# A change to a kernel

A Trainium2 kernel in raw Bass. Each change is traced through the code before it is run; then its result is given, and at the end why.

## The inputs

From the reference program:

~~~python
kernel_name = 'mk_gnn_preln_d1_gnn_r8_e1dc40'
_drawn_inputs = setup_inputs
def setup_inputs(seed: int=0):
    np.random.seed(seed)
    _w = jnp.asarray
    def _rec_inputs():
        import jax
        import jax.numpy as jnp
        _gk = jax.random.key(seed)
        x = -0.000202 + 1 * jax.random.normal(jax.random.fold_in(_gk, 1), (12500, 128), jnp.float32)
        src = jax.random.randint(jax.random.fold_in(_gk, 2), (200000,), 0, 12500, jnp.int32)
        dst = jax.random.randint(jax.random.fold_in(_gk, 3), (200000,), 0, 12500, jnp.int32)
        _o = jnp.argsort(dst, stable=True)
        src = src[_o]
        dst = dst[_o]
        edge_attr_128 = -8.16379e-05 + 0.999858 * jax.random.normal(jax.random.fold_in(_gk, 12), (200000, 128), jnp.float32)
        edge_weight = jax.random.uniform(jax.random.fold_in(_gk, 13), (200000,), jnp.float32, 0.0, 0.999998)
        return (x, src, dst, edge_attr_128, edge_weight)
    x, src, dst, edge_attr_128, edge_weight = _rec_inputs()
    def _L0_gnn_setup():
        import jax, jax.numpy as jnp
        import numpy as np
        N_NODES = 6250
        N_EDGES = 100000
        D = 128
        EPS = 1e-12
        key = jax.random.key(seed)
        ks = jax.random.split(key, 12)
        s = 1.0 / np.sqrt(D)
        return {'node_features': jax.random.normal(ks[0], (N_NODES, D), jnp.float32), 'edge_features': jax.random.normal(ks[1], (N_EDGES, D), jnp.float32), 'src': jax.random.randint(ks[2], (N_EDGES,), 0, N_NODES, jnp.int32), 'dst': jax.random.randint(ks[3], (N_EDGES,), 0, N_NODES, jnp.int32), 'edge_weight_raw': jax.random.uniform(ks[4], (N_EDGES,), jnp.float32), 'W_pool': jax.random.normal(ks[5], (D, D), jnp.float32) * s, 'b_pool': jnp.zeros((D,), jnp.float32), 'W1_self': jax.random.normal(ks[6], (D, D), jnp.float32) * s, 'W1_neigh': jax.random.normal(ks[7], (D, D), jnp.float32) * s, 'b1': jnp.zeros((D,), jnp.float32), 'W2_self': jax.random.normal(ks[8], (D, D), jnp.float32) * s, 'W2_neigh': jax.random.normal(ks[9], (D, D), jnp.float32) * s, 'b2': jnp.zeros((D,), jnp.float32)}
    _L0_gnn_all = _L0_gnn_setup()
    _L0_gnn_in = {k: v for k, v in _L0_gnn_all.items() if k in ('W_pool', 'b_pool', 'W1_self', 'W1_neigh', 'b1', 'W2_self', 'W2_neigh', 'b2')}
    del _L0_gnn_all
    return {'x': x, 'src': src, 'dst': dst, 'edge_attr_128': edge_attr_128, 'edge_weight': edge_weight, 'L0_gnn_W_pool': _L0_gnn_in['W_pool'], 'L0_gnn_b_pool': _L0_gnn_in['b_pool'], 'L0_gnn_W1_self': _L0_gnn_in['W1_self'], 'L0_gnn_W1_neigh': _L0_gnn_in['W1_neigh'], 'L0_gnn_b1': _L0_gnn_in['b1'], 'L0_gnn_W2_self': _L0_gnn_in['W2_self'], 'L0_gnn_W2_neigh': _L0_gnn_in['W2_neigh'], 'L0_gnn_b2': _L0_gnn_in['b2']}
def setup_inputs(seed=0):
    import zlib
    import numpy as np
    out = dict(_drawn_inputs(seed))
    spreads = {'L0_gnn_b_pool': (0.0, 0.8), 'L0_gnn_b1': (0.0, 0.8), 'L0_gnn_b2': (0.0, 0.1)}
    factors = {'edge_weight': 8.0, 'L0_gnn_W_pool': 8.0, 'L0_gnn_W1_neigh': 8.0, 'L0_gnn_W2_neigh': 8.0}
    for name, (base, spread) in spreads.items():
        noise = np.random.default_rng([zlib.crc32(name.encode()), seed]).standard_normal(out[name].shape)
        drawn = base * np.exp(spread * noise) if base else spread * noise
        out[name] = jnp.asarray(drawn.astype(out[name].dtype))
    for name, factor in factors.items():
        out[name] = (out[name] * factor).astype(out[name].dtype)
    return out
~~~

## The kernel

This version passes the check below. Parts that the changes do not touch are left out, as marked.

~~~python
from contextlib import ExitStack
import concourse.bass as bass
from concourse import mybir
P = 128
D = 128
N = 12500
E = 200000
NT = 98
NP = NT * P
TS = 1563
EP = TS * P
T = 16
NB = (TS + T - 1) // T
GT = 4
NGR = (NT + GT - 1) // GT
NG = 16
NX = 16
NS = 3
RW = D + 1
NRS = 3
K = 88
LOADS = [1, 1, 2, 4, 5, 6, 6]
NGX = NGR + K // GT
# ... lines 24 to 41 stand in the diff
def through(phase, t):
    return phase * TS + min(t // 4 * 4 + 4, TS)
def ends_group(t):
    return t % 4 == 3 or t == TS - 1
def quad_mul(u):
    return through(QUADS[u][0], quad_steps(u)[-1])
PICKS = {(phase, t + j * n // NJ): [] for phase, t, n in QUADS for j in range(NJ)}
for u, (phase, t, n) in enumerate(QUADS):
    for j in range(NJ):
        PICKS[phase, t + j * n // NJ].append((u, j))
# ... lines 52 to 60 stand in the diff
PAT = {(QUADS[u][0], t): (u, i) for u in range(QN) for i, t in enumerate(quad_steps(u))}
RL = 16
NGS = 2
RATE = 2.25
STEPS = (SEQ, range(TS))
def row_step(phase, m):
    b = (STEPS[phase][int(P * (m + 1) / RATE)] + 8 + T - 1) // T
    return [t for t in range(T * b + 11, T * b + 7, -1) if phase or t not in XAT][0]
ROWA = [(phase, row_step(phase, m)) for phase in range(2) for m in range((25, 26)[phase])]
NRA = [len([1 for ph, t in ROWA if ph == phase]) for phase in range(2)]
AAT = {pt: m for m, pt in enumerate(ROWA)}
NGP = 2
RLP = 32
PACE = [[28 if phase == 0 and 7 <= b < 37 else 36 for b in range(NB)] for phase in range(2)]
DUE = [[sum(pace[:b]) for b in range(NB + 1)] for pace in PACE]
def sync_step(phase, m):
    b = min(b for b in range(NB + 1) if DUE[phase][b] >= P * (m + 1)) + 1
    return [t for t in range(T * b + 8, T * b + 12) if (phase, t) not in AAT and (phase or t not in XAT)][0]
NRP = [len([b for b in range(NB - 2) if DUE[phase][b] // P < DUE[phase][b + 1] // P]) for phase in range(2)]
ROWS_SP = [(phase, sync_step(phase, m)) for phase in range(2) for m in range(NRP[phase])]
PAIR = {pt: m for m, pt in enumerate(ROWS_SP)}
ORDER = [{t: n for n, t in enumerate(steps)} for steps in STEPS]
assert all(t < TS and pt not in PAT for pt in ROWA + ROWS_SP for t in pt[1:])
FETCHED = set(ROWA) | set(ROWS_SP)
GORD = [(0, t) for t in SEQ if (0, t) not in PAT and (0, t) not in FETCHED] + \
    [(1, t) for t in range(TS) if (1, t) not in PAT and (1, t) not in FETCHED]
SLOT = {pt: n for n, pt in enumerate(GORD)}
AT = {t: n for n, t in enumerate(SEQ)}
H0 = 3
HE = 92
HS = 29
def slot_of(phase, t):
    return SLOT.get((phase, t))
def column(t):
    return XAT[t] if t in XAT else K + AT[t]
LAST = 8
BIG = 2.0 ** 126
NEG = -1.0e38
TINY = 1e-12
LOW = 2.0 ** 12
HIGH = 2.0 ** 14
ALU = mybir.AluOpType
ACT = mybir.ActivationFunctionType
F32 = mybir.dt.float32
BF16 = mybir.dt.bfloat16
F16 = mybir.dt.float16
# ... lines 107 to 112 stand in the diff
    return range(g * GT, min(g * GT + GT, NT))
def steps_of(b):
    return range(b * T, min(b * T + T, TS))
def hist_of(b):
    early = 2 * (HS - H0)
    if b < HS:
        return [k for k in (2 * (b - H0), 2 * (b - H0) + 1) if k >= 0]
    return [k for k in range(early, NB) if HS + (k - early) * (HE - HS) // (NB - early) == b]
AHEAD = 16
OWN_FIRST, OWN_EACH = 120, 57
OWN = {OWN_FIRST + OWN_EACH * g: g for g in range(NGR + 1)}
assert max(OWN) + AHEAD < TS and OWN_FIRST > SPL + AHEAD
def own_groups(b):
    return [g for g in range(3 * b, 3 * b + 3) if 0 <= g < NGR]
def own_load_block(g):
    return (OWN_FIRST + OWN_EACH * g - AHEAD) // T - 2
def own_store_block(g):
    return (OWN_FIRST + OWN_EACH * (g + 1)) // T + 1
def build(nc, x, src, srcq, srcr, dstx, ew, w_pool, b_pool, w1s, w1n, b1, w2s, w2n, b2, out):
# ... lines 132 to 138 left out
    with ExitStack() as ctx:
        def sb(name, shape, dt=F32):
            return ctx.enter_context(nc.sbuf_tensor(name, shape, dt))
        def ps(name, shape, dt=F32):
            return ctx.enter_context(nc.psum_tensor(name, shape, dt))
        def sem(name):
            return ctx.enter_context(nc.semaphore(name))
# ... lines 146 to 173 left out
        at = [0]
# ... lines 175 to 180 left out
            v = U[:, at[0] - n:at[0]]
            return v.rearrange("p (a b c) -> p a b c", b=shape[1], c=shape[2])
        NR = part(NRS, GT, RW)
        NTT = part(2, GT, P)
        RST = part(3, GT, D)
        X = part(3, GT, D)
        assert at[0] + (NHOT[1] - 5) * 4 * P <= K * D and (16 + 4 * NHOT[0]) * P <= K * D
        HOT = [[U[:, a:a + 4 * P].bitcast(F16) for a in range(16 * P, (16 + 4 * NHOT[0]) * P, 4 * P)],
               [CP[:, a:a + 4 * P].bitcast(F16) for a in range(16 * P, 36 * P, 4 * P)] +
               [U[:, a:a + 4 * P].bitcast(F16) for a in range(at[0], at[0] + (NHOT[1] - 5) * 4 * P, 4 * P)]]
        ends = CP[:, 12 * P:36 * P]
        EH = ends[:, 0:4 * P].bitcast(BF16).rearrange("p (k n) -> p k n", k=2)
        EONE = ends[:, 4 * P:6 * P].bitcast(BF16)
        EBIG = ends[:, 6 * P:7 * P].bitcast(BF16).rearrange("p (k n) -> p k n", k=2)
        EPART = ends[:, 7 * P:7 * P + 3 * P // 2].bitcast(BF16).rearrange("p (k n) -> p k n", k=3)
        ECOL = ends[:, 9 * P:13 * P]
        EIOTA = ends[:, 13 * P:17 * P].bitcast(I32)
        ECARRY = ends[:, 13 * P:21 * P].rearrange("p (k n) -> p k n", k=2)
# ... lines 199 to 204 stand in the diff
        QB = first[:, 8 * P:12 * P].bitcast(BF16)
        second = S[:, 1, :, :].rearrange("p t d -> p (t d)")
        wsq, bsq, wscale = second[:, 4 * P:5 * P], second[:, 5 * P:6 * P], second[:, 6 * P:7 * P]
        F = sb("F", [P, 3, GT, D])
        CX = sb("CX", [P, P + 1])
        W = sb("W", [P, 5, D])
        BO = [sb(f"BO{i}", [P, D]) for i in range(2)]
        ident = sb("ident", [P, P])
        upper = sb("upper", [P, P])
        ones = sb("ones", [P, P])
        nxi = sb("nxi", [P, 2], I32)
        nx = sb("nx", [P, 1])
        CN = sb("CN", [P, NGR])
        ac = sb("ac", [P, 1])
        eqf = sb("eqf", [P, 1])
        dg = S[:, NS - 1, :, :].rearrange("p t d -> p (t d)")[:, TS:TS + 2 * P].rearrange("p (k n) -> p k n", k=2)
        abc = sb("abc", [P, P])
        cbc = sb("cbc", [P, P])
# ... lines 223 to 246 left out
        pT = [ps(f"pT{i}", [P, GT, P]) for i in range(2)]
# ... lines 248 to 309 left out
        s_sc = sem("s_sc")
        s_mt = sem("s_mt")
        s_nt = sem("s_nt")
        s_mm = sem("s_mm")
        s_rst = sem("s_rst")
        s_nsq = sem("s_nsq")
        s_rn = sem("s_rn")
        s_hn = sem("s_hn")
        s_hend = sem("s_hend")
        s_hst = [sem(f"s_hst{i}") for i in range(3)]
        s_qt = sem("s_qt")
        s_qh = sem("s_qh")
        s_qp = sem("s_qp")
        s_qc = sem("s_qc")
        s_x2 = [sem(f"s_xx{i}") for i in range(3)]
        s_y = sem("s_y")
        s_si = [sem(f"s_si{i}") for i in range(2)]
        s_o2 = sem("s_o2")
# ... lines 328 to 333 stand in the diff
        s_sp = sem("s_sp")
        s_sd = [sem(f"s_sd{i}") for i in range(2)]
        s_ring = [sem(f"s_ring{i}") for i in range(3)]
        s_os = [sem(f"s_os{i}") for i in range(3)]
        s_ost = [sem(f"s_ost{i}") for i in range(3)]
        def rows(tab, g):
            n = len(tiles_of(g))
            return tab[g * GT * P:(g * GT + n) * P, :].rearrange("(j p) d -> p j d", p=P)
        def uses(slot, n, of):
            return len(range(slot, of, n))
        def all_done(eng, sems, of, times=1):
            for i, s in enumerate(sems):
                eng.wait_ge(s, 16 * uses(i, len(sems), of) * times)
        def arrived(eng, sems, i, of=0, times=1):
            n = len(sems)
            eng.wait_ge(sems[i % n], 16 * (times * uses(i % n, n, of) + i // n + 1))
        iota2 = pC[:, :].bitcast(BF16).rearrange("p (n t) -> p n t", t=8)
        def bank(g):
            return g % 2 if g < NGR else 0
        def part_of(g, k):
            r = tiles_of(g)
# ... lines 355 to 362 stand in the diff
        def scaled(t):
            return (pT, pM)[t // 4 % 2][1][:, t % 4, :]
        def picked(phase):
            return pM[0][:, :, :].rearrange("p a b -> p (a b)"), (pR[0], pC)[phase][:, :]
        def sources(phase):
            return (pR[1], pH)[phase][:, :]
        def raw(g):
            if g >= NGR:
                return XR[:, (g - NGR) * GT:(g - NGR + 1) * GT, :]
            return A[:, g * GT:g * GT + len(tiles_of(g)), :]
        def in_quad(bank, n):
            return bank[:, 0:n * P].rearrange("p (k n) -> p k n", k=n)
        def run_end(g):
            n = len(tiles_of(g))
            return pR[g % 2][:, 0:n * P]
        def turned(g):
            return F[:, g % 3, :, :] if g >= NGR else raw(g)
        def projected(g):
            return raw(g) if g >= NGR else F[:, g % 3, 0:len(tiles_of(g)), :]
        def raw_arrived(eng, g):
            if g >= NGR:
                for i in range((g - NGR) * GT, (g - NGR + 1) * GT):
                    arrived(eng, s_xg, i)
            else:
                eng.wait_ge(s_x[max(i for i in range(len(LOADS)) if sum(LOADS[:i]) <= g)], 16)
# ... lines 388 to 390 left out
        def _(sp):
# ... lines 392 to 395 left out
            for i, n in enumerate(LOADS):
# ... lines 397 to 408 left out
            for i, b in enumerate((b1, b2)):
                sp.dma_start(BO[i][:, :], b.rearrange("(a d) -> a d", a=1).to_broadcast([P, D])).then_inc(s_b, 16)
            for i, w in enumerate((w1s, w1n, w2s, w2n)):
# ... lines 412 to 449 left out
            def fetch_rows(phase, b):
                for q in range(DUE[phase][b], min(DUE[phase][b + 1], P * NRP[phase])):
                    k, p = phase * NRP[0] + q // P, q % P
                    if p == 0 and k >= NGP:
                        ph, before = ROWS_SP[k - NGP]
                        sp.wait_ge(s_mul, ph * TS + before + 1)
# ... lines 456 to 471 left out
            def load_sources(u):
                phase = QUADS[u][0]
# ... lines 474 to 481 left out
            def store_own1(g):
# ... lines 483 to 485 left out
                sp.dma_start(rows(own1tab, g), raw(g)).then_inc(s_os[g % 3], 16)
            def load_feat(g):
# ... lines 488 to 490 left out
                sp.dma_start(raw(g), rows(feat, g)).then_inc(s_ring[g % 3], 16)
# ... lines 492 to 522 left out
        def _(pool):
            pool.memset(ident[:, :], 0.0).then_inc(s_cst, 1)
# ... lines 525 to 529 left out
            pool.affine_select(out=ident[:, :], in_=ident[:, :], compare_op=ALU.not_equal, fill=1.0,
# ... lines 531 to 536 left out
            def edge_phase(phase):
                table = (feat, htab)[phase]
                for t in [t for ph, t in GORD if ph == phase]:
                    n = slot_of(phase, t)
                    if n >= NG:
                        ph, before = GORD[n - NG]
                        pool.wait_ge(s_mul, ph * TS + before + 1)
# ... lines 544 to 587 left out
        def _(act):
# ... lines 589 to 593 left out
            def normalise(g):
                act.wait_ge(s_st, g + 1)
                for j in tiles_of(g):
                    v = raw(g)[:, j % GT, :]
                    ins = act.activation(v, v, ACT.Relu, scale=rstd[:, j:j + 1], bias=nmr[:, j:j + 1])
# ... lines 599 to 605 left out
            for i in range(NGR + 3):
# ... lines 607 to 612 left out
                if i == 13:
                    act.wait_ge(s_m, 1)
                    act.activation(C[:, :], M[:, :], ACT.Identity, scale=-NEG, bias=neg[:, 0:1]).then_inc(s_c, 1)
            ahead = []
            def fetch_row(to, phase, reg, s):
                at = act.snap(reg, donate=True)
                act.dma_start(to.bitcast(U8), flat[phase][bass.ds(at, 4 * D)].rearrange("(a d) -> a d", a=1))\
                    .then_inc(s, 16)
            def fetch_rows(phase, t):
                if t not in ORDER[phase]:
                    return
                n = ORDER[phase][t]
                for q in [q for q in range(int(RATE * n), int(RATE * (n + 1))) if q < P * NRA[phase]]:
                    k, p = phase * NRA[0] + q // P, q % P
                    if p == 0 and k >= NGS:
                        ph, before = ROWA[k - NGS]
                        act.wait_ge(s_mul, ph * TS + before + 1)
                    if p % RL == 0:
                        ahead[:] = [act.alloc_register(f"arow{k}_{p + r}") for r in range(RL)]
                        act.load(ahead, IX[k:k + 1, p:p + RL])
                    fetch_row(GA[p:p + 1, k % NGS, :], phase, ahead[p % RL], s_arow[k % NGS])
            def multiply(phase, t):
                n = slot_of(phase, t)
# ... lines 636 to 642 stand in the diff
                    act.wait_ge(s_arow[k % NGS], 16 * P * (k // NGS + 1))
                    v = GA[:, k % NGS, :]
                elif (phase, t) in PAIR:
                    k = PAIR[phase, t]
                    act.wait_ge(s_prow[k % NGP], 16 * P * (k // NGP + 1))
                    v = GP[:, k % NGP, :]
                elif n is None:
                    act.wait_ge(s_feat, NGR + XAT[t] // GT + 1)
                    v = XR[:, XAT[t], :]
                else:
                    arrived(act, s_g, n)
                    v = G[:, n % NG, :]
# ... lines 655 to 660 stand in the diff
                    act.wait_ge(s_pq, u)
                    high, low = picked(phase)
                    act.activation(ROWS[phase][:, 0, :], high, ACT.Copy)
                    act.activation(ROWS[phase][:, 1, :], low, ACT.Copy, scale=1.0 / LOW).then_inc(s_ac, 1)
# ... lines 665 to 676 stand in the diff
            all_done(act, s_fst, NGR)
            for b in range(NB):
                r = steps_of(b)
                for t in r:
                    multiply(0, t)
                    split(0, t)
                if b == 0:
                    act.wait_ge(s_ws, 1)
                if b >= NS:
                    arrived(act, s_sst, b - NS)
                act.activation(S[:, b % NS, 0:len(r), D], WS[:, r[0]:r[-1] + 1], ACT.Copy).then_inc(s_wc, 1)
                if b == 1:
                    act.activation(HB[:, :], PRV, ACT.Copy)
                    act.activation(LB[:, :], CUR, ACT.Copy).then_inc(s_hl, 1)
                if 0 <= b - 1 < NGX - NGR:
                    deviation(NGR + b - 1)
                if 0 <= b - 2 < NGX - NGR:
                    normalise(NGR + b - 2)
                if 0 <= b - 5 < NGX - NGR:
                    rectify(NGR + b - 5)
            def carry_rows(phase, g):
# ... lines 698 to 701 left out
                act.activation(ECARRY[:, g % 2, 0:n * P], run_end(g), ACT.Copy).then_inc(s_fc, 1)
            def squares(g):
# ... lines 704 to 708 left out
                act.drain()
                act.activation(nr[:, r[0]:r[-1] + 1], ss[:, r[0]:r[-1] + 1], ACT.Sqrt).then_inc(s_nsq, 1)
            def unit_rows(g):
                act.wait_ge(s_rn, g + 1)
                for j in tiles_of(g):
                    ins = act.activation(A[:, j, :], RST[:, g % 3, j % GT, :], ACT.Relu,
                                         scale=rn[:, j:j + 1])
# ... lines 716 to 727 left out
            for b in range(NB):
                for t in steps_of(b):
                    multiply(1, t)
                    split(1, t)
                    if t in OWN:
                        g = OWN[t]
                        if g < NGR:
                            n = len(tiles_of(g))
                            act.wait_ge(s_qt, g + 1)
                            act.activation(NTT[:, g % 2, 0:n, :], in_quad(pR[0], n), ACT.Copy).then_inc(s_qh, 1)
# ... lines 738 to 740 left out
        def _(dve):
            def link(ins):
                dve.drain()
            dve.memset(neg[:, :], NEG)
            dve.memset(eps5[:, :], 1e-5).then_inc(s_v, 1)
            def stats(g):
                raw_arrived(dve, g)
                for j in tiles_of(g):
                    ins = dve.bn_stats(st6[:, g % 2, j % GT, :], raw(g)[:, j % GT, :])
# ... lines 750 to 753 left out
            def scales(g):
# ... lines 755 to 758 left out
                dve.scalar_tensor_tensor(out=nmr[:, c], in0=mv[:, c, 0], scalar=-1.0, in1=rstd[:, c],
                                         op0=ALU.mult, op1=ALU.mult).then_inc(s_st, 1)
            def turn(g):
# ... lines 762 to 766 left out
                dve.tensor_copy(turned(g), pT[bank(g)][:, 0:len(tiles_of(g)), :]).then_inc(s_h0, 1)
# ... lines 768 to 774 left out
            def scale_pool():
                ints = wscale.bitcast(I32)
                dve.wait_ge(s_w, 16)
                dve.tensor_tensor(wsq, W[:, 0, :], W[:, 0, :], ALU.mult).then_inc(s_wq, 1)
                dve.wait_ge(s_bb, 16)
                link(dve.tensor_tensor(bsq, BB[:, :], BB[:, :], ALU.mult))
                dve.wait_ge(s_wn, 1)
                link(dve.scalar_tensor_tensor(out=wscale, in0=pC[:, 0:P], scalar=float(D), in1=bsq,
                                              op0=ALU.mult, op1=ALU.add))
                link(dve.tensor_scalar(ints, ints, 23, None, ALU.logical_shift_right))
                link(dve.tensor_scalar(ints, ints, 2, 29, ALU.add, ALU.max))
                link(dve.tensor_scalar(ints, ints, 1, None, ALU.logical_shift_right))
                link(dve.tensor_scalar(ints, ints, -1, 205, ALU.mult, ALU.add))
                link(dve.tensor_scalar(ints, ints, 23, None, ALU.logical_shift_left))
                dve.tensor_tensor(BB[:, :], BB[:, :], wscale, ALU.mult)
                dve.tensor_tensor(W[:, 0, :], W[:, 0, :], wscale, ALU.mult).then_inc(s_wt, 1)
            def scale_others():
# ... lines 792 to 794 left out
                link(dve.tensor_scalar(ints, ints, 23, None, ALU.logical_shift_right))
                link(dve.tensor_scalar(ints, ints, -1, 254, ALU.mult, ALU.add))
                link(dve.tensor_scalar(ints, ints, 23, None, ALU.logical_shift_left))
                dve.wait_ge(s_b, 96)
                dve.tensor_scalar(W[:, 3:5, :], W[:, 3:5, :], 1.0 / HIGH, None, ALU.mult)
                dve.tensor_scalar(W[:, 2, :], W[:, 2, :], unscale[:, 0:1], None, ALU.mult).then_inc(s_wt, 1)
            scale_pool()
            for i in range(NGR + 3):
# ... lines 803 to 815 left out
                if i == 14:
# ... lines 817 to 819 left out
                    link(dve.tensor_scalar(ints, ints, 16, TWO, ALU.logical_shift_left, ALU.bitwise_or))
                    dve.tensor_copy(QB[0:QN, :], QX[0:QN, :]).then_inc(s_qe, 1)
                    dve.wait_ge(s_ixl, 16)
                    dve.tensor_scalar(IX[:, :], IX[:, :], 9, None, ALU.logical_shift_left).then_inc(s_ix, 1)
# ... lines 824 to 827 left out
            def prelude():
# ... lines 829 to 834 left out
                dve.tensor_tensor(ac[:, :], eqf[:, :], M[:, 0:1], ALU.mult)
                dve.tensor_tensor(nx[:, :], nx[:, :], eqf[:, :], ALU.mult)
                link(dve.tensor_scalar(CN[:, :], CN[:, :], -float(GT * P), None, ALU.mult))
                link(dve.scalar_tensor_tensor(out=nx[:, :], in0=nx[:, :], scalar=-4.0 * NP, in1=TMP[:, 0:1],
                                              op0=ALU.mult, op1=ALU.add))
                dve.tensor_scalar(CN[:, :], CN[:, :], nx[:, 0:1], None, ALU.add)
                link(dve.tensor_tensor_scan(TMP[:, :], M[:, :], EW[:, :], 0.0, ALU.mult, ALU.add))
# ... lines 842 to 844 left out
                dve.tensor_scalar(nident[:, :], ident[:, :], -1.0, None, ALU.mult)
                dve.tensor_scalar(kcode[:, :].bitcast(I32), ki[:, :].rearrange("p (j k) -> p j k", k=2)[:, :, 1],
                                  16, TWO, ALU.logical_shift_left, ALU.bitwise_or)
                dve.tensor_scalar(dg[:, 0, :], ident[:, :], ac[:, 0:1], None, ALU.mult)
                dve.tensor_scalar(dg[:, 1, :], ident[:, :], TMP[:, TS - 1:TS], None, ALU.mult).then_inc(s_dg, 1)
                dve.memset(CX[:, 0:1], 0.0)
                dve.tensor_scalar(PRV[:, :], CUR[:, :], 7, None, ALU.logical_shift_right)
                dve.wait_ge(s_bc, 1)
                link(dve.tensor_copy(abc[:, :], pC[:, 0:P]))
                link(dve.tensor_scalar(cbc[:, :], abc[:, :], -NEG, NEG, ALU.mult, ALU.add))
                link(dve.tensor_tensor_scan(cwx[:, 1:P + 1], abc[:, :], pC[:, P:2 * P], 0.0, ALU.mult, ALU.add))
                link(dve.tensor_tensor(scr[:, :], cwx[:, 0:P], ident[:, :], ALU.mult))
                link(dve.tensor_reduce(cw1[:, :], scr[:, :], mybir.AxisListType.X, ALU.add))
                dve.tensor_scalar(CUR[:, :], CUR[:, :], 127, None, ALU.bitwise_and)
                link(dve.tensor_copy(pC[:, :], again))
                dve.tensor_tensor_scan(WS[:, :], M[:, :], EW[:, :], cw1[:, 0:1], ALU.mult,
                                       ALU.add).then_inc(s_ws, 1)
            def combine(phase, t):
# ... lines 863 to 867 left out
                elif i == 0 and phase:
# ... lines 869 to 876 left out
                dve.drain()
# ... lines 878 to 881 left out
                else:
                    ins = dve.scalar_tensor_tensor(out=o, in0=prev, scalar=M[:, t:t + 1], in1=g,
                                                   op0=ALU.mult, op1=ALU.add)
# ... lines 885 to 900 left out
            def run_ends():
                dve.wait_ge(s_hist, NB)
                dve.tensor_copy(deg[:, :], pH[:, 0:NT]).then_inc(s_hc, 1)
                dve.drain()
# ... lines 905 to 907 left out
            def run_indices():
                dve.wait_ge(s_cum, 1)
                link(dve.tensor_copy(tot[:, :], pC[:, 0:NT]))
                link(dve.tensor_tensor_scan(inc[:, :], ones[:, 0:NT], tot[:, :], 0.0, ALU.mult, ALU.add))
# ... lines 912 to 915 left out
            def carry(phase):
                w = (abc, cbc)[phase == 0]
                dve.wait_ge(s_lt, phase + 1)
                dve.tensor_tensor_scan(CX[:, 1:P + 1], w[:, :], pC[:, 0:P], 0.0,
                                       (ALU.mult, ALU.add)[phase == 0],
                                       (ALU.add, ALU.max)[phase == 0]).then_inc(s_cx, 1)
                dve.wait_ge(s_cp, phase + 1)
                link(dve.tensor_scalar(scr[:, :], pC[:, P:2 * P], (M, C)[phase == 0][:, 0:1], None,
                                       (ALU.mult, ALU.add)[phase == 0]))
# ... lines 925 to 934 left out
                for g in range(2):
                    end_hots(phase, g)
            def end_hots(phase, g):
                k, n = phase * NGR + g, len(tiles_of(g))
                if g >= 2:
                    dve.wait_ge(s_fx, k - 1)
                dve.tensor_scalar(EH[:, g % 2, 0:n * P], ECOL[:, 0:n * P], CN[:, g:g + 1], None,
                                  ALU.is_equal).then_inc(s_eh, 1)
            def pick(u, j):
                phase, k = QUADS[u][0], u * NJ + j
                if j == 0:
                    arrived(dve, s_si, u)
                    dve.wait_ge(s_o2, k)
                    link(dve.tensor_copy(sources(phase), SE[phase][:, u % 2, :]))
                if k >= NHOT[phase]:
                    dve.wait_ge(s_od, max(phase * K1, k - NHOT[phase] + 1))
                dve.tensor_scalar(HOT[phase][k % NHOT[phase]], sources(phase).bitcast(BF16), kcode[:, j:j + 1], None,
                                  ALU.is_equal).then_inc(s_o2, 1)
# ... lines 953 to 964 stand in the diff
                dve.tensor_tensor(raw(g), in_quad(pR[g % 2], n), BO[0][:, :].unsqueeze(1).to_broadcast([P, n, D]),
                                  ALU.add).then_inc(s_rc, 1)
            def keep_own(g):
                dve.wait_ge(s_qp, g + 1)
                if g >= 3:
                    arrived(dve, s_os, g - 3, NGR)
                n = len(tiles_of(g))
                dve.tensor_tensor(F[:, g % 3, 0:n, :], in_quad(pR[1], n),
                                  BO[1][:, :].unsqueeze(1).to_broadcast([P, n, D]), ALU.add).then_inc(s_qc, 1)
            def beside(b, i):
                if i == 0 and b == H0:
                    dve.wait_ge(s_hl, 1)
                for k in hist_of(b):
                    if i == (3, 11)[k % 2]:
                        one_hots(k)
                if (b, i) == (HE + 1, 12):
                    run_ends()
                if (b, i) == (HE + 2, 6):
                    run_indices()
                for n, g in enumerate(own_groups(b)):
                    if i == 4 * n + 2:
                        add_own1(g)
                split(0, T * b + i)
                if i == 1 and 0 <= b - 2 < NGX - NGR:
                    scales(NGR + b - 2)
                if i == 5 and 0 <= b - 1 < NGX - NGR:
                    stats(NGR + b - 1)
                if i == 7 and 0 <= b - 3 < NGX - NGR:
                    turn(NGR + b - 3)
                if i == 14 and 0 <= b - 4 < NGX - NGR:
                    add_bias(NGR + b - 4)
            prelude()
            for b in range(NB):
                for t in steps_of(b):
# ... lines 999 to 1004 stand in the diff
            def node_scales(g):
                r = tiles_of(g)
                c = slice(r[0], r[-1] + 1)
                for j in r:
                    arrived(dve, s_n, j)
                link(dve.tensor_scalar(sc2[:, c], NR[:, g % NRS, 0:len(r), D], TINY, None, ALU.max))
                link(dve.reciprocal(sc1[:, c], sc2[:, c]))
                link(dve.tensor_tensor(sc1[:, c], sc1[:, c], has[:, c], ALU.mult))
                dve.tensor_tensor(sc2[:, c], sc1[:, c], rdeg[:, c], ALU.mult).then_inc(s_sc, 1)
            def copy_rows(phase, g):
                n = len(tiles_of(g))
                k = phase * NGR + g
                dve.wait_ge(s_mt, k + 1)
                dve.wait_ge(s_fc, k + 1)
                dve.tensor_tensor(NTT[:, g % 2, 0:n, :], pT[g % 2][:, 0:n, :], in_quad(ECARRY[:, g % 2, :], n),
                                  (ALU.max, ALU.add)[phase]).then_inc(s_nt, 1)
            def own_part(phase, j):
                return (X, RST)[phase][:, j // GT % 3, j % GT, :]
            def add_scaled(phase, g, to):
                dve.wait_ge(s_mm, phase * NGR + g + 1)
                arrived(dve, s_ring, g, NGR, (1, 3)[phase])
                for j in tiles_of(g):
                    ins = dve.scalar_tensor_tensor(out=to[:, j % GT, :], in0=pM[g % 2][:, j % GT, :],
                                                   scalar=(sc1, sc2)[phase][:, j:j + 1], in1=own_part(phase, j),
                                                   op0=ALU.mult, op1=ALU.add)
                return ins
            def scale_rows(g):
# ... lines 1032 to 1034 left out
                link(dve.tensor_scalar(nr[:, c], nr[:, c], TINY, 1.0 / HIGH, ALU.max, ALU.mult))
# ... lines 1036 to 1042 left out
                    end_hots(0, g + 2)
                node_scales(g)
                copy_rows(0, g)
                if g >= 2:
                    scale_rows(g - 2).then_inc(s_rn, 1)
                if g >= 1:
                    add_own(g - 1)
            add_own(NGR - 1)
            scale_rows(NGR - 2).then_inc(s_rn, 1)
            link(scale_rows(NGR - 1))
            for j in tiles_of(NGR - 1):
                ins = dve.tensor_scalar(A[:, j, :], RST[:, (NGR - 1) % 3, j % GT, :], rn[:, j:j + 1], 0.0,
                                        ALU.mult, ALU.max)
            ins.then_inc(s_hend, 1)
            dve.wait_ge(s_b, 96)
            for t in range(TS):
                combine(1, t)
                split(1, t)
                if OWN.get(t, 0) >= 1:
# ... lines 1062 to 1067 stand in the diff
                    end_hots(1, i + 2)
                if i < NGR:
                    copy_rows(1, i)
                if i >= 1:
                    g = i - 1
                    n = len(tiles_of(g))
                    link(add_scaled(1, g, pM[g % 2]))
                    arrived(dve, s_x2, g)
                    if g >= 3:
                        arrived(dve, s_ost, g - 3)
                    dve.scalar_tensor_tensor(out=F[:, g % 3, 0:n, :], in0=pM[g % 2][:, 0:n, :], scalar=0.0,
                                             in1=X[:, g % 3, 0:n, :], op0=ALU.max,
                                             op1=ALU.add).then_inc(s_y, 1)
        @block.tensor
        def _(pe):
            def project(o, lhs, w):
                return pe.matmul(o, lhs, W[:, w, :], start=True, stop=True)
            def turn(g):
                pe.wait_ge(s_norm, g + 1)
                if g >= 2:
                    pe.wait_ge(s_h0, g - 1 if g < NGR else g)
                for j in tiles_of(g):
                    ins = pe.transpose(pT[bank(g)][:, j % GT, :], raw(g)[:, j % GT, :], ident[:, :])
# ... lines 1091 to 1102 left out
            pe.transpose(pC[:, P:2 * P], wscale, ident[:, :]).then_inc(s_wr, 1)
# ... lines 1104 to 1109 left out
            def histogram(k):
                pe.wait_ge(s_oh, k + 1)
                r = steps_of(k)
                for i, t in enumerate(r):
                    v = 2 * (k % 2) + i // 8
                    ins = pe.matmul(pH[:, 0:NT], LO[:, v, :, i % 8], HI[:, v, :, i % 8],
                                    start=(t == 0), stop=(t == TS - 1))
                ins.then_inc(s_hist, 1)
            def read_picked(u):
                pe.wait_ge(s_ac, u + 1)
                if u >= 1:
                    pe.wait_ge(s_mul, quad_mul(u - 1))
                for i in range(4):
                    c = slice(i * P, (i + 1) * P)
                    pe.matmul(pT[0][:, i, :], ROWS[QUADS[u][0]][:, 0, c], ident[:, :], start=True, stop=False)
                    ins = pe.matmul(pT[0][:, i, :], ROWS[QUADS[u][0]][:, 1, c], ident[:, :], start=False, stop=True)
                ins.then_inc(s_pq, 1)
            def picks(phase, t):
                for u, j in PICKS.get((phase, t), ()):
# ... lines 1129 to 1136 stand in the diff
                    for i in range(2):
                        hot = HOT[phase][k % NHOT[phase]][:, 4 * P * i:4 * P * (i + 1)]
                        v = 2 * j + i
                        for n, o in enumerate(picked(phase)):
                            ins = pe.matmul(o, AB[:, v, n, :], hot, start=(v == 0), stop=(v == NT - 1))
                    ins.then_inc(s_od, 1)
                if (phase, t) in READ:
                    read_picked(READ[phase, t])
            def project_own1(g):
                if g >= 2:
                    pe.wait_ge(s_rc, g - 1)
                n = len(tiles_of(g))
                for i, j in enumerate(tiles_of(g)):
                    ins = project(in_quad(pR[g % 2], n)[:, i, :], A[:, j, :], 1)
                ins.then_inc(s_rp, 1)
# ... lines 1152 to 1168 stand in the diff
            pe.matmul(pC[:, P:2 * P], ones[:, :], dg[:, 1, :], start=True, stop=True).then_inc(s_bc, 1)
            for b in range(NB):
                if 0 <= b - 3 < NGX - NGR:
                    turn(NGR + b - 3)
                if 0 <= b - 4 < NGX - NGR:
                    pool_features(NGR + b - 4)
                for g in own_groups(b):
                    project_own1(g)
                for t in steps_of(b):
                    picks(0, t)
                    for n in SPLIT_PLACES[0].get(t, ()):
                        split(0, n)
                    for k in hist_of(b):
                        if t % T == (7, 15)[k % 2]:
                            histogram(k)
                    if t == T * (HE + 2):
                        pe.wait_ge(s_hc, 1)
                        pe.matmul(pC[:, 256:256 + NT], upper[:, :], deg[:, :], start=True, stop=True)
                        pe.matmul(pC[:, 0:NT], ones[:, :], deg[:, :], start=True,
                                  stop=True).then_inc(s_cum, 1)
            def carry(phase):
                pe.wait_ge(s_cmb, (phase + 1) * TS)
                last = TS - 1
                pe.transpose(pC[:, 0:P], SR[phase][:, last // T % NS, last % T, 0:D], ident[:, :]).then_inc(s_lt, 1)
                pe.wait_ge(s_cx, phase + 1)
                pe.transpose(pC[:, P:2 * P], CX[:, 0:P], ident[:, :]).then_inc(s_cp, 1)
# ... lines 1195 to 1212 left out
            def node_stage(phase, read):
                for g in range(2):
                    run_carries(phase, g)
                for g in range(NGR):
                    k = phase * NGR + g
                    for j in tiles_of(g):
                        arrived(pe, s_n, j, phase * NT)
                        ins = pe.transpose(pT[g % 2][:, j % GT, :], NR[:, g % NRS, j % GT, 0:D], ident[:, :])
# ... lines 1221 to 1229 left out
            carry(0)
            pe.wait_ge(s_wt, 2)
            node_stage(0, s_rst)
            pe.wait_ge(s_hn, NGR - 1)
            pe.wait_ge(s_hend, 1)
            def turn_own(g):
                if g >= 1:
                    pe.wait_ge(s_qh, g)
                arrived(pe, s_ring, g, NGR, 2)
                n = len(tiles_of(g))
                for i in range(n):
                    ins = pe.transpose(in_quad(pR[0], n)[:, i, :], RST[:, g % 3, i, :], ident[:, :])
                ins.then_inc(s_qt, 1)
            def project_own(g):
                pe.wait_ge(s_qh, g + 1)
                if g >= 1:
                    pe.wait_ge(s_qc, g)
                n = len(tiles_of(g))
# ... lines 1248 to 1257 stand in the diff
                    g = OWN[t + AHEAD]
                    if g < NGR:
                        turn_own(g)
                    if g >= 1:
                        project_own(g - 1)
            carry(1)
            node_stage(1, s_y)
_NAMES = ["x", "src", "srcq", "srcr", "dstx", "ew", "w_pool", "b_pool", "w1s", "w1n", "b1", "w2s", "w2n", "b2"]
def kernel(x, src, dst, edge_attr_128, edge_weight, L0_gnn_W_pool, L0_gnn_b_pool, L0_gnn_W1_self,
           L0_gnn_W1_neigh, L0_gnn_b1, L0_gnn_W2_self, L0_gnn_W2_neigh, L0_gnn_b2):
    import numpy as np
    import concourse.bacc as bacc
    from concourse.bass_utils import run_bass_kernel_spmd
    def filled(a, before, n, value):
        a = np.asarray(a)
        o = np.full((n,) + a.shape[1:], value, a.dtype)
        o[before:before + a.shape[0]] = a
        return o
    dstx = filled(dst, 1, EP + 1 + TS, N)
    dstx[0] = -1
    order = sorted(range(TS), key=column)
# ... lines 1279 to 1281 left out
    given = [filled(x, 0, NP, 0), srcs[:, order], srcq, srcr, dstx, filled(edge_weight, 0, EP, 0),
# ... lines 1283 to 1294 left out
~~~

## The check

Each version is built for the chip and then run in the instruction-level simulator with its race detector on. The run must end, and the outputs must be finite and agree with the reference within bounds. A version can fail by a data race, a semaphore race, a deadlock, NaN or inf, wrong values, a read of memory that it has not written, or a refusal by the build. The simulator fills memory that was never written with NaN and refuses most reads of bytes that still belong to an earlier tile. The race detector takes semaphore waits and drains, with what follows from them, as order. Queue order serves between TensorE's matmuls and transposes, except in the row-tile case below; on another engine it does not order a compute instruction's write after an earlier compute instruction's read, whatever the distance. It also counts as data races, when nothing orders them, two engines on one PSUM bank and 32-partition quadrant, reads included; two matmuls from different row tiles of one tiling mode into one bank and quadrant; and two Pool instructions in which different Q7 cores both read or both write the same 16 partitions, the cores being counted from each operand's start partition. A wait on an engine's compute instruction covers its earlier compute instructions. Most reads of SBUF or PSUM bytes last written under another tensor's name are refused, padding included.

## Change 1, to the kernel above

~~~diff
--- before.py
+++ after.py
@@ -24,18 +24,18 @@
 XAT = {128 + 5 * i: i for i in range(K)}
 SEQ = [t for t in range(TS) if t not in XAT]
 NJ = NT // 2
-SPL = 36
+SPL = 66
 SPL1 = 160
-Q1 = [(0, 460, 104)] + [(0, 564 + 53 * i, 53) for i in range(18)]
-Q2 = [(1, SPL + 46 * i, 46) for i in range(32)]
+Q1 = [(0, 460, 104)] + [(0, 564 + 56 * i, 56) for i in range(17)]
+Q2 = [(1, SPL + 47 * i, 47) for i in range(31)]
 QUADS = Q1 + Q2
 QN = len(QUADS)
 K1 = len(Q1) * NJ
-NPART = 2
+NWORK = 3
 NHOT = (8, 10)
 def quad_steps(u):
     phase, t, n = QUADS[u]
-    t = (t + n + 25) // 4 * 4
+    t = (t + n + 29) // 4 * 4
     while t % 16 == 8 or phase == 0 and any(t + i in XAT for i in range(4)):
         t += 4
     return range(t, t + 4)
@@ -52,9 +52,15 @@
 SOURCES = {(phase, max(t // T - 3, 0)): u for u, (phase, t, n) in enumerate(QUADS)}
 TAKEN = {(phase, t + n + 7): u for u, (phase, t, n) in enumerate(QUADS)}
 READ = {(phase, t + n + 11): u for u, (phase, t, n) in enumerate(QUADS)}
-SPLIT = [[(g, k) for r in range(0, NGR, w) for k in range(NPART) for g in range(r, min(r + w, NGR))] for w in (2, 4)]
-SPLIT_COUNT = [{gk: 1 + [o for o in order if o[0] % 2 == gk[0] % 2].index(gk) for gk in order} for order in SPLIT]
-SPLIT_STEPS = [{n: SPL1 + 4 * n for n in range(NPART * NGR)}, {n: n * 2 // 3 for n in range(NPART * NGR)}]
+LASTBIT = {(phase, t + n + 19): u for u, (phase, t, n) in enumerate(QUADS)}
+UNSIGN = {(phase, t + n + 25): u for u, (phase, t, n) in enumerate(QUADS)}
+SPLIT = [[(g, k) for r in range(0, NGR, w) for k in range(NWORK) for g in range(r, min(r + w, NGR))] for w in (2, 4)]
+def by_vector(g, k):
+    return k == 0 or g % 3 > 0
+SPLIT_COUNT = [{gk: 1 + [o for o in order if by_vector(*o) == by_vector(*gk)].index(gk) for gk in order}
+               for order in SPLIT]
+SPLIT_DONE = [len([o for o in SPLIT[0] if by_vector(*o) == v]) for v in (False, True)]
+SPLIT_STEPS = [{n: SPL1 + 4 * n for n in range(NWORK * NGR)}, {n: n * 7 // 8 for n in range(NWORK * NGR)}]
 SPLIT_PLACES = [{t: [n for n in places if places[n] == t] for t in places.values()} for places in SPLIT_STEPS]
 assert max(SPLIT_PLACES[1]) < SPL
 SCALAR_LAG = 6
@@ -107,6 +113,7 @@
 I32 = mybir.dt.int32
 TWO = 0x40000000
 U8 = mybir.dt.uint8
+U32 = mybir.dt.uint32
 def tiles_of(g):
     if g >= NGR:
         return range(NGR * GT + (g - NGR) * GT, NGR * GT + (g - NGR + 1) * GT)
@@ -199,6 +206,7 @@
         BB = sb("BB", [P, D])
         nident = sb("nident", [P, P], F16)
         unscale = sb("unscale", [P, 1])
+        odd = sb("odd", [P, GT * D], U32)
         kcode = sb("kcode", [P, NJ])
         first = S[:, 0, :, :].rearrange("p t d -> p (t d)")
         QX = first[:, 0:8 * P]
@@ -328,6 +336,8 @@
         s_od = sem("s_od")
         s_ac = sem("s_ac")
         s_pq = sem("s_pq")
+        s_lb = sem("s_lb")
+        s_us = sem("s_us")
         s_qi = sem("s_qi")
         s_qe = sem("s_qe")
         s_qs = sem("s_qs")
@@ -355,8 +365,8 @@
             a, c = r[0], r[-1] + 1
             return AB[:, a:c, k, :]
         def split_done(eng, phase, g, k):
-            before = phase * NPART * len(range(g % 2, NGR, 2))
-            eng.wait_ge(s_sd[g % 2], before + SPLIT_COUNT[phase][g, k])
+            v = by_vector(g, k)
+            eng.wait_ge(s_sd[v], phase * SPLIT_DONE[v] + SPLIT_COUNT[phase][g, k])
         def split_bank(phase, g):
             bank = (pR[g % 2], (pR[0], pR[1], pM[0][:, :, :].rearrange("p a b -> p (a b)"), pC)[g % 4])[phase]
             return in_quad(bank, len(tiles_of(g)))
@@ -636,7 +646,7 @@
                 fetch_rows(phase, t)
                 if (phase, t) in PAT:
                     u, i = PAT[phase, t]
-                    act.wait_ge(s_pq, u + 1)
+                    act.wait_ge(s_us, u + 1)
                     v = pT[0][:, i, :]
                 elif (phase, t) in AAT:
                     k = AAT[phase, t]
@@ -655,6 +665,10 @@
                 if t % 4 == 0 and (phase or t >= 8):
                     act.wait_ge(s_cmb, phase * TS + max(t - 4, 0))
                 act.activation(scaled(t), v, ACT.Copy, scale=EW[:, t:t + 1]).then_inc(s_mul, 1)
+                if (phase, t) in UNSIGN:
+                    u = UNSIGN[phase, t]
+                    act.wait_ge(s_lb, u + 1)
+                    act.activation(pT[0][:, :, :], pT[0][:, :, :], ACT.Abs).then_inc(s_us, 1)
                 if (phase, t) in TAKEN:
                     u = TAKEN[phase, t]
                     act.wait_ge(s_od, (u + 1) * NJ)
@@ -665,12 +679,12 @@
             def split(phase, t):
                 for n in SPLIT_PLACES[phase].get(t - SCALAR_LAG, ()):
                     g, k = SPLIT[phase][n]
-                    if g % 2 == 0:
-                        act.wait_ge(s_sp, phase * NPART * NGR + n + 1)
+                    if not by_vector(g, k):
+                        act.wait_ge(s_sp, phase * NWORK * NGR + n + 1)
                         if phase == 0:
                             act.drain()
-                        act.activation(part_of(g, k), split_bank(phase, g), ACT.Copy,
-                                       scale=(1.0, LOW)[k]).then_inc(s_sd[0], 1)
+                        act.activation(part_of(g, k - 1), split_bank(phase, g), ACT.Copy,
+                                       scale=(1.0, LOW)[k - 1]).then_inc(s_sd[0], 1)
             act.wait_ge(s_ew, 16)
             act.wait_ge(s_ix, 1)
             act.wait_ge(s_h0, NGR)
@@ -953,12 +967,24 @@
             def split(phase, t):
                 for n in SPLIT_PLACES[phase].get(t, ()):
                     g, k = SPLIT[phase][n]
-                    if g % 2:
-                        if (phase, g, k) == (1, 1, 0):
+                    if by_vector(g, k):
+                        if (phase, g, k) == (1, 0, 0):
                             all_done(dve, s_hst, NGR)
-                        dve.wait_ge(s_sp, phase * NPART * NGR + n + 1)
-                        dve.tensor_scalar(part_of(g, k), split_bank(phase, g), (1.0, LOW)[k], None,
-                                          ALU.mult).then_inc(s_sd[1], 1)
+                        dve.wait_ge(s_sp, phase * NWORK * NGR + n + 1)
+                        if k:
+                            dve.tensor_scalar(part_of(g, k - 1), split_bank(phase, g), (1.0, LOW)[k - 1], None,
+                                              ALU.mult).then_inc(s_sd[1], 1)
+                        else:
+                            bits, flags = split_bank(phase, g).bitcast(U32), in_quad(odd, len(tiles_of(g)))
+                            link(dve.tensor_scalar(flags, bits, 31, None, ALU.logical_shift_left))
+                            dve.scalar_tensor_tensor(out=raw(g).bitcast(U32), in0=bits, scalar=0xFFFFFFFE, in1=flags,
+                                                     op0=ALU.bitwise_and, op1=ALU.bitwise_or).then_inc(s_sd[1], 1)
+            def last_bits(phase, t):
+                if (phase, t) in LASTBIT:
+                    dve.wait_ge(s_pq, LASTBIT[phase, t] + 1)
+                    bits = pT[0][:, :, :].bitcast(U32)
+                    dve.scalar_tensor_tensor(out=bits, in0=bits, scalar=31, in1=bits, op0=ALU.logical_shift_right,
+                                             op1=ALU.bitwise_or).then_inc(s_lb, 1)
             def add_own1(g):
                 dve.wait_ge(s_rp, g + 1)
                 n = len(tiles_of(g))
@@ -999,6 +1025,7 @@
                     combine(0, t)
                     for u, j in PICKS.get((0, t), ()):
                         pick(u, j)
+                    last_bits(0, t)
                     beside(b, t % T)
             carry(0)
             dve.wait_ge(s_od, K1)
@@ -1062,6 +1089,7 @@
                     keep_own(OWN[t] - 1)
                 for u, j in PICKS.get((1, t), ()):
                     pick(u, j)
+                last_bits(1, t)
             carry(1)
             for i in range(NGR + 1):
                 if i + 2 < NGR:
@@ -1129,8 +1157,8 @@
                     k = u * NJ + j
                     if k == 0:
                         pe.wait_ge(s_add, NGX)
-                        split_done(pe, 0, NGR - 1, NPART - 1)
-                        split_done(pe, 0, NGR - 2, NPART - 1)
+                        split_done(pe, 0, NGR - 1, 2)
+                        split_done(pe, 0, NGR - 2, 2)
                     if j == 0 and u >= 1:
                         pe.wait_ge(s_ac, u)
                     pe.wait_ge(s_o2, k + 1)
@@ -1152,17 +1180,20 @@
             def split(phase, n):
                 g, k = SPLIT[phase][n]
                 o = split_bank(phase, g)
-                if k:
-                    split_done(pe, phase, g, k - 1)
-                    pe.matmul(o, nident[:, :], part_of(g, k - 1), start=False, stop=True,
+                if k == 2:
+                    split_done(pe, phase, g, 1)
+                    pe.matmul(o, nident[:, :], part_of(g, 0), start=False, stop=True,
                               skip_group_check=True).then_inc(s_sp, 1)
+                elif k == 1:
+                    split_done(pe, phase, g, 0)
+                    pe.matmul(o, ident[:, :], raw(g), start=True, stop=True).then_inc(s_sp, 1)
                 else:
                     if phase == 0:
                         pe.wait_ge(s_rc, NGR)
                         arrived(pe, s_ring, g)
                     w = (2, 4)[phase]
                     if g >= w:
-                        split_done(pe, phase, g - w, NPART - 1)
+                        split_done(pe, phase, g - w, 2)
                     pe.matmul(o, ident[:, :], raw(g), start=True, stop=True).then_inc(s_sp, 1)
             pe.wait_ge(s_dg, 1)
             pe.matmul(pC[:, 0:P], ones[:, :], dg[:, 0, :], start=True, stop=True)
@@ -1248,10 +1279,10 @@
                 for i in range(n):
                     ins = project(in_quad(pR[1], n)[:, i, :], NTT[:, g % 2, i, :], 3)
                 ins.then_inc(s_qp, 1)
-            for n in range(NPART * NGR):
+            for n in range(NWORK * NGR):
                 split(1, n)
-            split_done(pe, 1, NGR - 1, NPART - 1)
-            split_done(pe, 1, NGR - 2, NPART - 1)
+            split_done(pe, 1, NGR - 1, 2)
+            split_done(pe, 1, NGR - 2, 2)
             for t in range(TS):
                 picks(1, t)
                 if t + AHEAD in OWN:
~~~

### Trace

**1. The hunks in order.**
- Constants: `SPL` 36→66. `Q1` has 1+17 quads and `Q2` has 31. `NPART`=2 becomes `NWORK`=3, and the `quad_steps` offset goes 25→29.
- Tables: `LASTBIT` (t+n+19), `UNSIGN` (t+n+25), `by_vector`, new `SPLIT_COUNT`, `SPLIT_DONE`, and `SPLIT_STEPS[1]` = `n * 7 // 8`.
- `U32`; SBUF tensor `odd` [P, 512] U32; semaphores `s_lb`, `s_us`.
- `split_done` now counts per engine on `s_sd[v]`.
- ACT: `PAT` steps wait `s_us`. A new `Abs` runs in place on `pT[0]`. `split` handles k=1,2 of groups with g%3==0.
- DVE: `split` gains k=0 (`odd`, then `raw(g)`). `last_bits` works in place on `pT[0]`. Two calls to it are added.
- PE: `split` gains a middle matmul. The waits at `picks` and before phase 1 now name part 2.

**2. What the encoding does.** Values of `raw(g)` are copied by an identity matmul into a PSUM bank. DVE computes `(bits & 0xFFFFFFFE) | bits << 31`, so the last mantissa bit becomes the sign. After the gather, `bits | bits >> 31` restores the last bit and `Abs` clears the sign. This needs non-negative tables. `unit_rows` ends in Relu and the last group in `max 0`. The features pass through `rectify`, whose body is left out.

**3. Split semaphores.** Does each `s_sd` still have one incrementing engine? `s_sd[1]` is incremented only by DVE and `s_sd[0]` only by ACT. NGR=25. Groups with g%3==0 are 0,3,...,24, nine in all, so ACT does 18 per phase and DVE does 75−18=57. `SPLIT_DONE` computes the same [18, 57], independent of phase order. Both engines walk `SPLIT` by rising n, so count equals position. The semaphores are sound.

**4. PE split, phase 1, g=0.** For k=0 the identity matmul fills `pR[0]` and `s_sp` becomes 76. DVE waits for 75+0+1=76 and writes `raw(0)`. For k=1 PE waits `split_done(...,0)` and rewrites the bank after DVE's read. ACT takes part 0 into AB, and PE k=2 waits `split_done(...,1)` before it subtracts. Reuse of a bank by g=4 waits for part 2 of g=0. DVE's overwrite of `raw(g)` follows PE's read of it through `s_sp`, and the `htab` stores are covered by `all_done(dve, s_hst, NGR)` at (1,0,0), which is first in the order. These accesses are ordered.

**5. Is the single buffer `odd` safe between two k=0 splits?** Each k=0 split issues:
`link(dve.tensor_scalar(flags, bits, 31, ...))`, which writes `odd` and then drains;
`dve.scalar_tensor_tensor(out=raw(g)..., in1=flags, ...).then_inc(s_sd[1], 1)`, which reads `odd` and is followed by no drain.
In phase 0 the places are 160+4n, so at least one `combine(0, t)` lies between two of them, and its `dve.drain()` is printed. The write and the read are ordered there.

**6. The same in phase 1.** Places are n*7//8: n=0→0, n=1→0, n=2→1, n=3→2, n=4→3. The order has width 4: n=0 is (0,0), n=1 is (1,0), n=2 is (2,0), n=3 is (3,0). So `SPLIT_PLACES[1][0]` is [0, 1], both k=0 and both on DVE. The queue at t=0 is: wait `s_sp`≥76; write `odd`; drain; read `odd` (g=0); wait `s_sp`≥77; write `odd` (g=1); drain. The drain inside `link` comes after the second write. Both groups have four tiles, so all 512 columns of `odd` coincide.

**7. Can the wait for 77 carry the order?** PE raises `s_sp` to 77 at `split(1, 1)`. That is k=0 with phase 1 and g=1 < w=4, so it has no `split_done`, and the preceding `split(1, 0)` has none either. Nothing on PE's path observes the DVE read of `odd` for g=0, so the wait gives no edge. The write for g=1 is unordered against the read for g=0. DVE queue order does not order a write after an earlier read for this check. This is a data race.

**8. Other coinciding pairs.** n=8,9 fall at step 7 with k=2 and do not touch `odd`. n=16,17 are k=1. n=24,25 fall at step 21 and are (8,0),(9,0), both k=0. PE's waits there are `split_done(…, 4, 2)` and `split_done(…, 5, 2)`, which concern older work. The hazard recurs.

**9. `last_bits` operands.** `bits = pT[0][...]` is both `in0` and `in1`, so one DVE instruction takes two tensor inputs from PSUM. The Trainium skill's PSUM page allows at most one, and says the second is read as zeros without an error. The other printed DVE operations keep one side in SBUF, for example `ECARRY` in `copy_rows`. With zeros for the second, the result would be only bit 31 shifted down, a denormal or 0, so every gathered quad row is lost. Whether the builder refuses the pair cannot be read from the code.

**10. `pT[0]` order and progress.** PE `read_picked` raises `s_pq`, DVE waits it and raises `s_lb`, ACT waits that and raises `s_us`, and the PAT multiply waits `s_us`. The next `read_picked` waits `quad_mul(u-1)`. For last quad of `Q2`: t=1476, n=47, LASTBIT 1542, UNSIGN 1548, PAT 1552..1555, all under 1563. Last of `Q1`: 1460+56=1516, UNSIGN 1541, PAT 1544 → 1548 by the %16 rule. DVE at t+n+19 needs multiplies no later than t+n+22, which ACT issues before its wait at t+n+25. No cycle shows.

**11. Phase 1 start.** The last split is at 74*7//8=64 < 66, and ACT's follow 6 steps later. PE issues all the splits before its picks and then waits `split_done` for part 2 of the last two groups, so the quad banks are free when `picks(1, 66)` comes.

**12. Weighing.** Two faults stand. The unordered rewrite of `odd` at phase 1, t=0 holds on every schedule, since no wait or drain lies between the read and the write. The double PSUM operand would give wrong values, which only the final comparison shows, or a refusal if the builder tests it. On the printed lines, the forecast is that the race detector reports `odd` first, with a build refusal as the main alternative.

Verdict before the run: it fails with a data race (chance of passing: 6 in 100).

### Result

The version was refused by the build.

~~~text
AssertionError: scalar_tensor_tensor: in0 and in1 cannot both be in PSUM; an instruction reads at most one non-scalar input from PSUM (copy one to SBUF first)
  line 1323, in kernel: build(nc, *args, out)
  line 754, in build: @block.vector
  line 1028, in _: last_bits(0, t)
  line 986, in last_bits: dve.scalar_tensor_tensor(out=bits, in0=bits, scalar=31, in1=bits, op0=ALU.logical_shift_right,
~~~

## Trying a fix

Step 9 already names the refused pair: line 986 of `last_bits`, reached from line 1028, gives `scalar_tensor_tensor` the same `pT[0]` view as `in0` and `in1`. One input must come from SBUF; `odd` is idle by then. Steps 6 to 8's unordered rewrite of `odd` is mended too.

~~~diff
--- before.py
+++ after.py
@@ -976,4 +976,5 @@
                                               ALU.mult).then_inc(s_sd[1], 1)
                         else:
+                            dve.drain()
                             bits, flags = split_bank(phase, g).bitcast(U32), in_quad(odd, len(tiles_of(g)))
                             link(dve.tensor_scalar(flags, bits, 31, None, ALU.logical_shift_left))
@@ -983,7 +984,7 @@
                 if (phase, t) in LASTBIT:
                     dve.wait_ge(s_pq, LASTBIT[phase, t] + 1)
-                    bits = pT[0][:, :, :].bitcast(U32)
-                    dve.scalar_tensor_tensor(out=bits, in0=bits, scalar=31, in1=bits, op0=ALU.logical_shift_right,
-                                             op1=ALU.bitwise_or).then_inc(s_lb, 1)
+                    bits, flags = pT[0][:, :, :].bitcast(U32), in_quad(odd, GT)
+                    link(dve.tensor_scalar(flags, bits, 31, None, ALU.logical_shift_right))
+                    dve.tensor_tensor(bits, bits, flags, ALU.bitwise_or).then_inc(s_lb, 1)
             def add_own1(g):
                 dve.wait_ge(s_rp, g + 1)
~~~

Each last-bit instruction now reads one PSUM tensor, and the drain in `link` orders the write of `odd` before its read. The new drain orders every k=0 rewrite after the previous read; `combine` drains between two `last_bits` calls. No semaphore count or tile changes. The risks left are the immediate `0xFFFFFFFE`, which must survive as raw bits, left-out code that assumed the old split between engines, and a sign left in a table. Chance of passing: 73 in 100.

The patched version passed the check.

The patch cures both faults: the bit pattern is the intended one, the inputs are one PSUM and one SBUF tensor, and `odd` is drained before each rewrite. The run, in the simulator and not on a chip, tested both hunks together, so the race is argued only from the code. It adds one instruction and one drain per quad, and one drain per k=0 split. In phase 0 `combine` already drains between splits, so there the added drain is surplus.

## Why change 1 failed

The deciding rule is that a VectorE instruction takes at most one tensor input from PSUM; the Trainium skill's PSUM page gives it, and the builder asserts it. Before the change nothing rewrote the gathered rows in `pT[0]`, so no such pair was needed. The second fault's rule is that a write to `odd` after an earlier read by the same engine needs a drain or a wait that follows from that read.

The trace in hindsight. Step 9 quoted the one-PSUM-input rule, but step 12 ranked it second. Step 9 said a refusal "cannot be read from the code" and gave the wrong values that zeros would bring. A refusal comes before any simulation, so a plain breach of an operand rule, with one bank in `in0` and `in1`, had to outrank any race.

Step 12 is also wrong that no wait lies between the read and the write of `odd`: the wait for `s_sp` at 77 lies there, as step 6 lists, but by step 7 it does not follow from the read and so orders nothing.

Steps 6 to 8 still recount correctly, but no run shows that race: the first build stopped before simulation, and the patched version has `dve.drain()` before the write of `flags`.

To carry over. When a change adds a VectorE instruction with two tensor inputs, check the memory of each; if both are PSUM, forecast a build refusal ahead of any race, since the builder checks operands before anything runs.
